# A change to a kernel

A Trainium2 kernel in raw Bass. Each change is traced through the code before it is run; then its result is given, and at the end why.

## The kernel

This version passes the check below. Parts that the changes do not touch are left out, as marked.

~~~python
from contextlib import ExitStack
import concourse.bass as bass
from concourse import mybir
F32, I32 = mybir.dt.float32, mybir.dt.int32
ALU, ACT, AX = mybir.AluOpType, mybir.ActivationFunctionType, mybir.AxisListType
P = 128
D = 256
KD = D // P
EXPERTS = 6
SLOTS = 18
WIN = P * SLOTS
SUBS = 3
SUB_SLOTS = SLOTS // SUBS
TILES = 12
STRETCH = P * TILES
PARTS = 2
SPAN_SLOTS = PARTS * TILES
SPAN = PARTS * STRETCH
PAIRS = SPAN_SLOTS // 2
FW = D + 2
# ... lines 21 to 25 left out
def gat_moe(nc, a, out):
    n_edges, edge_rows = a["n_edges"], 125
    nodes = a["x"].shape[0]
    blocks = nodes // P
    groups = blocks // 2
    spans = -(-n_edges // SPAN)
    stretches = spans * PARTS
    cols = spans * SPAN_SLOTS
    all_windows = -(-n_edges // WIN)
    assert spans % 2 == 0 and all_windows * SLOTS <= cols and all_windows * WIN <= spans * SPAN
    x_g = a["x"].rearrange("(g h p) c -> g p h c", h=2, p=P)
    out_g = out.rearrange("(g h p) c -> g p h c", h=2, p=P)
    feat = nc.dram_tensor("feat_table", [nodes, FW], F32, kind="Internal").ap()
    ps_table = nc.dram_tensor("ps_table", [nodes, FW], F32, kind="Internal").ap()
    ft_table = nc.dram_tensor("ft_table", [nodes, D], F32, kind="Internal").ap()
    pt_table = nc.dram_tensor("pt_table", [nodes, FW], F32, kind="Internal").ap()
    starts = nc.dram_tensor("window_starts", [1, blocks], I32, kind="Internal").ap()
    bases = nc.dram_tensor("stretch_bases", [1, stretches], I32, kind="Internal").ap()
    e_flat = nc.dram_tensor("e_flat", [spans * SPAN], F32, kind="Internal").ap()
    root = ExitStack()
    def tile(name, shape, dt=F32, on=root):
        return on.enter_context(nc.sbuf_tensor(name, shape, dt))
    def bank(name, on, shape=(P, 512)):
# ... lines 49 to 55 left out
    def load_window(engine, start, tiles, loaded):
        for to, of in tiles:
            engine.dma_start(to, of[bass.ds(start, WIN)].rearrange("(p k) -> p k", k=SLOTS)).then_inc(loaded, 16)
    with root:
        iota_i = tile("iota_i", [P, P], I32)
        iota = tile("iota", [P, P])
# ... lines 62 to 68 left out
        w_sign = tile("w_sign", [P, FW])
        b_fc = tile("b_fc", [P, D])
        rb2 = tile("rb2", [P, EXPERTS])
        w_st = tile("w_st", [P, KD, 2, FW])
        w_fc = tile("w_fc", [P, KD, D])
        base = tile("base", [P, stretches])
        node_of = tile("node_of", [P, stretches])
# ... lines 76 to 103 left out
        with ExitStack() as s:
# ... lines 105 to 131 left out
            with nc.Block() as block:
                @block.sync
                def _(sp):
                    sp.dma_start(dst_rows[:, :], a["dst"][0:n_edges].rearrange("(p c) -> p c", p=edge_rows)).then_inc(dst_in, 16)
                    sp.dma_start(w_attn[:, :], a["w_attn"].partition_broadcast(P)).then_inc(attn_in, 16)
                    for part in range(2):
                        sp.dma_start(w_st[:, :, part, 0:D],
                                     a["w_st"][:, part * D:(part + 1) * D].rearrange("(k p) n -> p k n", p=P)).then_inc(attn_in, 16)
                    sp.dma_start(w_fc[:, :, :], a["w_fc"].rearrange("(k p) n -> p k n", p=P)).then_inc(attn_in, 16)
                    sp.dma_start(begins[:, :], a["dst"][0:spans * SPAN].rearrange("(n r) -> r n", r=STRETCH)[0:1, :], allow_slow_non_contiguous=True).then_inc(begins_in, 16)
# ... lines 142 to 148 left out
                def _(gp):
                    gp.iota(block_base_i[:, :], [[P, blocks]], base=0, channel_multiplier=0).then_inc(counted, 1)
                    gp.iota(first_i[:, :], [[0, 1]], base=0, channel_multiplier=P).then_inc(counted, 1)
                    gp.iota(iota_i[:, :], [[1, P]], base=0, channel_multiplier=0).then_inc(counted, 1)
                    gp.iota(node_id_i[:, :], [[P, blocks]], base=0, channel_multiplier=1).then_inc(counted, 1)
# ... lines 154 to 157 left out
                    gp.memset(w_sign[:, D + 1:FW], -NEG_SLOPE)
# ... lines 159 to 165 left out
                    gp.indirect_dma_start(piece_row[:, :], None, a["dst"].rearrange("(r c) -> r c", c=PIECE),
                                          bass.IndirectOffsetOnAxis(ap=piece_i[:, :], axis=0)).then_inc(row_in, 16)
# ... lines 168 to 176 left out
                def _(dve):
# ... lines 178 to 180 left out
                    dve.tensor_copy(iota[:, :], iota_i[:, :])
# ... lines 182 to 186 left out
                    dve.tensor_tensor(below[:, :, :], last_f[:, :].unsqueeze(1).to_broadcast([edge_rows, blocks, pieces]),
                                      block_base[0:edge_rows, :].unsqueeze(2).to_broadcast([edge_rows, blocks, pieces]),
# ... lines 189 to 202 left out
                    for part in range(2):
                        for k in range(KD):
                            dve.scalar_tensor_tensor(unused[:, k, part, :], w_st[:, k, part, 0:D], 1.0, w_attn[:, :], ALU.mult, ALU.mult,
                                                     accum_out=w_st[:, k, part, D:D + 1]).then_inc(sign_ok, 1)
                    dve.wait_ge(sign_ok, 2 + 2 * KD)
                    dve.tensor_scalar(w_st[:, :, :, D + 1:FW], w_st[:, :, :, D:D + 1], -1.0, None, ALU.mult).then_inc(sign_ok, 1)
                    for part in range(2):
                        w_part = w_st[:, :, part, 0:D]
                        dve.tensor_tensor(w_part, w_part, w_abs[:, :].unsqueeze(1).to_broadcast([P, KD, D]), ALU.mult).then_inc(sign_ok, 1)
# ... lines 212 to 214 left out
                    dve.tensor_scalar(node_of[:, :], base_bank[:, 0:stretches], node_id[:, 0:1], None, ALU.add)
# ... lines 216 to 237 left out
        with ExitStack() as s:
# ... lines 239 to 241 left out
            proj = [tile(f"proj{l}", [P, 2, FW], F32, s) for l in range(lanes)]
# ... lines 243 to 247 left out
            product = [[bank(f"product{l}_{part}", s) for part in range(2)] for l in range(product_banks)]
# ... lines 249 to 252 left out
            def rows_of(table, r, l):
                return table[bass.ds((r * lanes + l) * P, P), :]
            def bank_free(l, banks):
                return banks if l >= banks else min(lanes + l - m for m in range(lanes) if m % banks == l % banks)
            with nc.Block() as block:
# ... lines 258 to 298 left out
                def _(pe):
# ... lines 300 to 307 left out
                    def project(r, l, first):
# ... lines 309 to 311 left out
                            pe.wait_ge(proj_ok, n + 1 - bank_free(l, product_banks))
                        for k in range(KD):
                            for part in range(2):
                                last = pe.matmul(product[l % product_banks][part][:, 0:FW], f_t[l][:, k, :], w_st[:, k, part, :],
                                                 start=k == 0, stop=k == KD - 1)
                        last.then_inc(product_ok, 1)
                    def step(r, first):
                        turn(r, 0, first)
                        for l in range(1, lanes):
                            turn(r, l, first)
                            project(r, l - 1, first)
                        project(r, lanes - 1, first)
                    step(0, True)
                    with pe.Fori(1, rounds) as r:
                        step(r, False)
                @block.scalar
                def _(act):
                    def copy_turned(r, l, first):
                        act.wait_ge(turned_ok, r * lanes + l + 1)
                        if not first:
                            act.wait_ge(proj_stored[l], 48 * r)
                        act.activation(f_t[l][:, :, :], turned[l % turn_banks][:, 0:D].rearrange("p (k n) -> p k n", k=KD), ACT.Copy).then_inc(ft_ok, 1)
                    def copy_product(r, l):
                        act.wait_ge(product_ok, r * lanes + l + 1)
                        for part in range(2):
                            last = act.activation(proj[l][:, part, :], product[l % product_banks][part][:, 0:FW], ACT.Copy)
                        last.then_inc(proj_ok, 1)
                        act.wait_ge(proj_ok, r * lanes + l + 1)
                        act.dma_start(rows_of(ps_table, r, l), proj[l][:, 0, :]).then_inc(proj_stored[l], 16)
                    def root(r):
                        act.wait_ge(var_ok, r + 1)
                        act.activation(std[:, :, :], std[:, :, :], ACT.Sqrt).then_inc(std_ok, 1)
                    def step(r, first, more):
                        copy_turned(r, 0, first)
                        for l in range(1, lanes):
                            copy_turned(r, l, first)
                            copy_product(r, l - 1)
                            if more and l == ROOT_AT:
                                root(r + 1)
                        copy_product(r, lanes - 1)
                    root(0)
                    step(0, True, True)
                    with act.Fori(1, rounds - 1) as r:
                        step(r, False, True)
                    step(rounds - 1, False, False)
                    for l in range(lanes):
                        act.wait_ge(proj_stored[l], 48 * rounds)
        node_terms = tile("node_terms", [P, blocks, 2])
        ring, z_ring = 12, 6
        HOT_FROM, HOT_SLOTS = 4, 3
        OPEN_AT, PART_AT = 14, (16, 20)
        SCORE_AT, HI_AT, LO_AT = 1, 2, (4, 7, 10)
# ... lines 364 to 370 stand in the diff
        with ExitStack() as s:
            idx = [tile(f"sc_idx{h}", [P, SPAN_SLOTS], I32, s) for h in range(2)]
            dst_cols = [tile(f"sc_dst{h}", [P, SPAN_SLOTS], I32, s) for h in range(2)]
            dst_row = [tile(f"sc_dst_row{h}", [P, SPAN], I32, s) for h in range(2)]
# ... lines 375 to 381 stand in the diff
            src_part = [tile(f"src_part{h}", [P, 2, SPAN_SLOTS], I32, s) for h in range(2)]
            weight = [tile(f"weight{h}", [P, SPAN_SLOTS], F32, s) for h in range(2)]
            lo_hot = [tile(f"lo_hot{h}", [P, SPAN_SLOTS, P], F32, s) for h in range(2)]
            hi_hot = [tile(f"hi_hot{h}", [P, SPAN_SLOTS, blocks], F32, s) for h in range(2)]
            ps_rows = [tile(f"ps_rows{r}", [P, FW], F32, s) for r in range(ring)]
            unused = [tile(f"sc_unused{r}", [P, FW], F32, s) for r in range(z_ring)]
            first_most = tile("first_most", [P, 1], F32, s)
            first_row = tile("first_row", [1, 1], F32, s)
            taken_off = tile("taken_off", [P, 1], F32, s)
# ... lines 391 to 396 stand in the diff
            open_ok, one_hot_ok, z_ok, dot_ok = (
                sem("sc_" + n, s) for n in ("open", "one_hot", "z", "dot"))
            part_ok, kept_ok, score_ok, exp_ok, hi_hot_ok, lo_hot_ok, added, taken_ok = (
                sem("sc_" + n, s) for n in ("part", "kept", "score", "exp", "hi_hot", "lo_hot", "added", "taken"))
            less_ok, weighed_ok, block_ok, block_kept, e_stored = (
                sem("sc_" + n, s) for n in ("less", "weighed", "block", "block_kept", "e_stored"))
            ft_loaded = [sem(f"sc_ft_loaded{j}", s) for j in range(FEATS)]
            feat_stored = [sem(f"sc_feat_stored{j}", s) for j in range(FEATS)]
            first_ok, first_turned = (sem("sc_" + n, s) for n in ("first", "first_turned"))
            def span_of(table, b):
                return table[bass.ds(b * SPAN, SPAN)].rearrange("(j p k) -> p j k", j=PARTS, k=TILES)
            def by_part(t):
                return t[:, :].rearrange("p (j k) -> p j k", j=PARTS)
            def feats(g):
                return range(FEATS) if not isinstance(g, int) or g < steps - 1 else range(blocks - FEATS * (steps - 1))
            with nc.Block() as block:
                @block.sync
                def _(sp):
                    def load_features(g, j, first):
                        if not first:
                            hold(sp, block_ok, FEATS * (g - 1) + j + 1)
                        sp.dma_start(ft_block[j][:, :, :], ft_table[bass.ds((FEATS * g + j) * P, P), :]).then_inc(ft_loaded[j], 16)
                    def store_scores(b):
                        hold(sp, score_ok, b + 1)
                        sp.dma_start(span_of(e_flat, b), e_all[:, bass.ds(b * SPAN_SLOTS, SPAN_SLOTS)].rearrange("p (j k) -> p j k", j=PARTS)).then_inc(e_stored, 16)
                    def step(g, first):
                        for h in range(2):
                            b = 2 * g + h
                            at = [sp.value_load(bases[0:1, bass.ds(PARTS * b + j, 1)], min_val=0, max_val=nodes - P) for j in range(PARTS)]
                            if not first:
                                hold(sp, dot_ok, STEP_SLOTS * g + SPAN_SLOTS * (h - 1))
                                hold(sp, part_ok, 2 * (b - 1))
                            sp.dma_start(by_part(idx[h]), span_of(a["src"], b)).then_inc(idx_in[h], 16)
                            sp.dma_start(by_part(dst_cols[h]), span_of(a["dst"], b)).then_inc(loaded[h], 16)
                            for j in range(PARTS):
                                sp.dma_start(pt_block[h][:, j, :], pt_table[bass.ds(at[j], P), :]).then_inc(loaded[h], 16)
                            sp.dma_start(dst_row[h][:, :], a["dst"][bass.ds(b * SPAN, SPAN)].partition_broadcast(P)).then_inc(loaded[h], 16)
                            for j in feats(g):
                                if (j > 0) == (h > 0):
                                    load_features(g, j, first)
                            if not first:
                                store_scores(b - 2)
                    step(0, True)
                    for to, of in late_loads:
                        sp.dma_start(to, of).then_inc(late_weights, 16)
                    with sp.Fori(1, steps - 1) as g:
                        step(g, False)
                    step(steps - 1, False)
                    for h in range(2):
                        store_scores(spans - 2 + h)
                    sp.wait_ge(e_stored, 16 * spans)
                @block.gpsimd
                def _(gp):
                    def step(g, first):
                        for q in range(STEP_SLOTS):
                            h, r, n = q // SPAN_SLOTS, q % ring, STEP_SLOTS * g + q
                            if q % SPAN_SLOTS == 0:
                                hold(gp, idx_in[h], 16 * (g + 1))
                            if q % 2 == 0 and (not first or q >= ring):
                                hold(gp, z_ok, n - ring + 2)
                            k = q % SPAN_SLOTS
                            gp.indirect_dma_start(ps_rows[r][:, :], None, ps_table,
                                                  bass.IndirectOffsetOnAxis(ap=idx[h][:, k:k + 1], axis=0)).then_inc(gathered[r // 2], 16)
                    step(0, True)
                    with gp.Fori(1, steps) as g:
                        step(g, False)
                @block.tensor
                def _(pe):
                    def add_exps(b, h, slots):
                        if slots[0] == 0:
                            pe.wait_ge(lo_hot_ok, 3 * (b + 1))
                            pe.wait_ge(weighed_ok, b + 1)
                        for k in slots:
                            ends = isinstance(b, int)
                            last = pe.matmul(node_sums[:, 0:blocks], lo_hot[h][:, k, :], hi_hot[h][:, k, :],
                                             start=ends and b == 0 and k == 0, stop=ends and b == spans - 1 and k == SPAN_SLOTS - 1,
                                             skip_group_check=True)
                        if slots[-1] == SPAN_SLOTS - 1:
# ... lines 475 to 482 stand in the diff
                    def first_maximum():
                        pe.wait_ge(first_ok, 1)
                        pe.wait_ge(block_kept, 2)
                        pe.transpose(block_bank[0:1, 0:P], first_most[:, :], ident[:, :]).then_inc(first_turned, 1)
                        pe.wait_ge(first_ok, 2)
                        pe.matmul(block_bank[:, P:P + 1], ones[0:1, :], first_row[:, :], start=True, stop=True).then_inc(first_turned, 1)
                    def step(g, first):
                        for q in range(STEP_SLOTS):
                            h, r, n = q // SPAN_SLOTS, q % z_ring, STEP_SLOTS * g + q
                            part, k = divmod(q % SPAN_SLOTS, TILES)
                            if q % SPAN_SLOTS == 0:
                                pe.wait_ge(loaded[h], 64 * (g + 1))
                            if k == 0:
# ... lines 496 to 502 stand in the diff
                            pe.matmul(pt_rows[r][:, 0:FW], ident[:, :], ps_rows[q % ring][:, :],
                                      start=False, stop=True).then_inc(z_ok, 1)
                            if first and q == FIRST_AT:
                                first_maximum()
                            if q in FEAT_AT and FEAT_AT.index(q) in feats(g):
                                if first and q > FIRST_AT:
                                    pe.wait_ge(taken_ok, 1)
                                block_features(g, FEAT_AT.index(q), first)
                            pair = q % SPAN_SLOTS // 2
                            if not first and q % 2 and pair >= HOT_FROM:
                                at = (pair - HOT_FROM) * HOT_SLOTS
                                add_exps(2 * g + h - 2, h, range(at, at + HOT_SLOTS))
                    step(0, True)
                    step(1, False)
                    with pe.Fori(2, steps - 1) as g:
                        step(g, False)
                    step(steps - 1, False)
                    for h in range(2):
                        add_exps(spans - 2 + h, h, range(SPAN_SLOTS))
                @block.scalar
                def _(act):
                    def exps(b, h):
                        act.wait_ge(less_ok, b + 1)
                        act.activation(weight[h][:, :], weight[h][:, :], ACT.Exp).then_inc(exp_ok, 1)
                    def weigh_rows(b, h, slots):
                        if slots[0] == 0:
                            act.wait_ge(exp_ok, b + 1)
                            act.wait_ge(hi_hot_ok, b + 1)
                        for k in slots:
                            last = act.activation(hi_hot[h][:, k, :], hi_hot[h][:, k, :], ACT.Copy, scale=weight[h][:, k:k + 1])
                        if slots[-1] == SPAN_SLOTS - 1:
                            last.then_inc(weighed_ok, 1)
                    def keep_features(g, j, first):
                        m = FEATS * g + j
                        act.wait_ge(block_ok, m + 1)
                        if not first:
                            act.wait_ge(feat_stored[j], 16 * g)
                        act.activation(feat_block[j][:, :], block_bank[:, 0:D], ACT.Copy).then_inc(block_kept, 1)
                        act.wait_ge(block_kept, m + 1)
                        act.dma_start(feat[bass.ds(m * P, P), 0:D], feat_block[j][:, :]).then_inc(feat_stored[j], 16)
                    def step(g, first):
                        for h in range(2):
                            if not (first and h == 0):
# ... lines 546 to 557 stand in the diff
                    step(steps - 1, False)
                    for j in range(FEATS):
                        act.wait_ge(feat_stored[j], 16 * (steps if j in feats(steps - 1) else steps - 1))
                    exps(spans - 1, 1)
                    weigh_rows(spans - 1, 1, range(SPAN_SLOTS))
                @block.vector
                def _(dve):
                    def dot(n, r):
                        dve.wait_ge(z_ok, n + 1)
                        dve.scalar_tensor_tensor(unused[r][:, :], pt_rows[r][:, 0:FW], 0.0, w_sign[:, :],
                                                 ALU.max, ALU.mult, accum_out=e_all[:, bass.ds(n, 1)]).then_inc(dot_ok, 1)
                    def open_span(g, h, first=False):
                        b = 2 * g + h
                        dve.wait_ge(idx_in[h], 16 * (g + 1))
                        dve.wait_ge(loaded[h], 64 * (g + 1))
                        dve.tensor_tensor(by_part(local[h]), by_part(dst_cols[h]),
                                          base[:, bass.ds(PARTS * b, PARTS)].unsqueeze(2).to_broadcast([P, PARTS, TILES]),
                                          ALU.subtract).then_inc(open_ok, 1)
                        if not first:
                            dve.wait_ge(lo_hot_ok, 3 * (b - 1))
# ... lines 578 to 609 stand in the diff
                        dve.wait_ge(score_ok, b + 1)
                        dve.scalar_tensor_tensor(weight[h][:, :], e_all[:, bass.ds(b * SPAN_SLOTS, SPAN_SLOTS)], taken_off[:, :],
                                                 limits[:, 1:2].to_broadcast([P, SPAN_SLOTS]), ALU.subtract, ALU.min).then_inc(less_ok, 1)
# ... lines 613 to 619 stand in the diff
                        dve.wait_ge(first_turned, 1)
                        dve.tensor_reduce(first_row[:, :], block_bank[0:1, 0:P], AX.X, ALU.max).then_inc(first_ok, 1)
                        dve.wait_ge(first_turned, 2)
                        dve.tensor_copy(taken_off[:, :], block_bank[:, P:P + 1]).then_inc(taken_ok, 1)
                    def step(g, first, more=True):
                        for q in range(STEP_SLOTS):
                            h, k, b = q // SPAN_SLOTS, q % SPAN_SLOTS, 2 * g + q // SPAN_SLOTS - 1
                            if more or h == 0:
                                if k == OPEN_AT:
                                    open_span(g + h, 1 - h, first and h == 0)
                                if k in PART_AT:
                                    one_hot_part(g + h, 1 - h, PART_AT.index(k))
                            dot(STEP_SLOTS * g + q, q % z_ring)
                            if first and h == 0:
                                continue
                            if k == SCORE_AT:
                                score(b, 1 - h)
# ... lines 637 to 646 stand in the diff
                    step(0, True)
                    step(1, False)
                    with dve.Fori(2, steps - 1) as g:
# ... lines 650 to 656 stand in the diff
            masked = lo_hot[0][:, :, :].rearrange("p k n -> p (k n)")[:, 0:cols]
            gaps = hi_hot[0][:, :, :].rearrange("p k n -> p (k n)")[:, 0:cols]
            extreme = at_least[0]
            turned_sb = tile("turned_sb", [1, 2], F32, s)
            verdict = tile("verdict", [P, 8], F32, s)
            rescale = tile("rescale", [P, 2], F32, s)
            total = tile("total", [P, blocks], F32, s)
            step_ok, found_ok, turned_ok, row_ok, spread_ok, off_ok, scale_ok, terms_ok, stored = (
                sem("j_" + n, s) for n in ("step", "found", "turned", "row", "spread", "off", "scale", "terms", "stored"))
            with nc.Block() as block:
                @block.vector
                def _(dve):
                    dve.tensor_tensor(masked, e_all[:, :], valid_all[:, :], ALU.mult).then_inc(step_ok, 1)
                    dve.tensor_scalar(gaps, valid_all[:, :], BIG, -BIG, ALU.mult, ALU.add).then_inc(step_ok, 1)
                    dve.tensor_reduce(extreme[:, 2:3], valid_all[:, :], AX.X, ALU.add)
                    dve.tensor_reduce(extreme[:, 0:1], e_all[:, :], AX.X, ALU.max).then_inc(found_ok, 1)
                    dve.wait_ge(step_ok, 2)
                    dve.tensor_tensor(masked, gaps, masked, ALU.subtract).then_inc(step_ok, 1)
                    dve.wait_ge(step_ok, 3)
                    dve.tensor_reduce(extreme[:, 1:2], masked, AX.X, ALU.max).then_inc(found_ok, 1)
                    dve.wait_ge(turned_ok, 1)
                    dve.tensor_reduce(turned_sb[:, :], pt_rows[0][0:1, 0:2 * P].rearrange("a (m n) -> a m n", m=2),
                                      AX.X, ALU.max).then_inc(row_ok, 1)
                    dve.wait_ge(spread_ok, 1)
                    dve.tensor_copy(shift[:, :], pt_rows[1][:, 0:3]).then_inc(step_ok, 1)
                    dve.wait_ge(step_ok, 4)
                    dve.tensor_tensor(rescale[:, 0:1], taken_off[:, :], shift[:, 0:1], ALU.subtract).then_inc(off_ok, 1)
                    dve.tensor_tensor(verdict[:, 0:1], shift[:, 0:1], shift[:, 1:2], ALU.add).then_inc(step_ok, 1)
                    dve.tensor_scalar(verdict[:, 1:2], shift[:, 2:3], float(n_edges), None, ALU.is_equal).then_inc(step_ok, 1)
                    dve.wait_ge(off_ok, 1)
                    dve.tensor_scalar(verdict[:, 2:3], rescale[:, 0:1], -RANGE_MAX, None, ALU.is_ge).then_inc(step_ok, 1)
                    dve.wait_ge(step_ok, 7)
                    dve.scalar_tensor_tensor(verdict[:, 3:4], verdict[:, 0:1], RANGE_MAX, verdict[:, 1:2],
                                             ALU.is_le, ALU.mult).then_inc(step_ok, 1)
                    dve.wait_ge(step_ok, 8)
                    dve.tensor_tensor(verdict[:, 4:5], verdict[:, 3:4], verdict[:, 2:3], ALU.mult).then_inc(step_ok, 1)
                    dve.wait_ge(step_ok, 9)
                    dve.scalar_tensor_tensor(fits[0:1, :], widest[:, :], float(WIN), verdict[0:1, 4:5], ALU.is_le, ALU.mult)
                    dve.wait_ge(scale_ok, 1)
                    dve.tensor_scalar(total[:, :], node_sums[:, 0:blocks], rescale[:, 1:2], 1e-37, ALU.mult, ALU.max).then_inc(step_ok, 1)
                    dve.wait_ge(step_ok, 10)
                    dve.reciprocal(node_terms[:, :, 1:2], total[:, :].unsqueeze(2)).then_inc(terms_ok, 1)
                    dve.tensor_copy(node_terms[:, :, 0:1], shift[:, 0:1].unsqueeze(1).to_broadcast([P, blocks, 1])).then_inc(terms_ok, 1)
                @block.scalar
                def _(act):
                    act.wait_ge(off_ok, 1)
                    act.activation(rescale[:, 1:2], rescale[:, 0:1], ACT.Exp).then_inc(scale_ok, 1)
                @block.sync
                def _(sp):
                    sp.wait_ge(terms_ok, 2)
                    sp.dma_start(feat[:, D:D + 2].rearrange("(b p) c -> p b c", p=P), node_terms[:, :, :]).then_inc(stored, 16)
# ... lines 708 to 710 left out
                def _(pe):
                    pe.wait_ge(found_ok, 2)
                    for m in range(2):
                        last = pe.transpose(pt_rows[0][0:1, m * P:(m + 1) * P], extreme[:, m:m + 1], ident[:, :])
                    last.then_inc(turned_ok, 1)
                    pe.matmul(pt_rows[1][:, 2:3], ones[:, :], extreme[:, 2:3], start=True, stop=True)
                    pe.wait_ge(row_ok, 1)
                    pe.matmul(pt_rows[1][:, 0:2], ones[0:1, :], turned_sb[:, :], start=True, stop=True).then_inc(spread_ok, 1)
        with ExitStack() as s:
# ... lines 720 to 722 left out
            ps_row = tile("any_ps", [P, FW], F32, s)
            pt_row = tile("any_pt", [P, FW], F32, s)
            z = tile("any_z", [P, FW], F32, s)
# ... lines 726 to 728 left out
            with nc.Block() as block:
# ... lines 730 to 741 left out
                def _(gp):
                    fit = gp.value_load(fits[0:1, 0:1], min_val=0, max_val=1)
                    with gp.If(fit == 0):
                        with gp.Fori(0, all_windows) as w:
                            hold(gp, loaded, 32 * (w + 1))
                            hold(gp, clamped, w + 2)
                            for k in range(SLOTS):
                                hold(gp, dot_ok, SLOTS * (w + 1) + k)
                                gp.indirect_dma_start(ps_row[:, :], None, ps_table,
                                                      bass.IndirectOffsetOnAxis(ap=idx[:, k:k + 1], axis=0)).then_inc(gathered, 16)
                                gp.indirect_dma_start(pt_row[:, :], None, pt_table,
                                                      bass.IndirectOffsetOnAxis(ap=dst_idx[:, k:k + 1], axis=0)).then_inc(gathered, 16)
                @block.vector
                def _(dve):
                    fit = dve.value_load(fits[0:1, 0:1], min_val=0, max_val=1)
                    with dve.If(fit == 0):
# ... lines 758 to 760 left out
                        with dve.Fori(0, all_windows) as w:
                            dve.wait_ge(loaded, 32 * (w + 1))
                            dve.tensor_scalar(valid_all[:, bass.ds(w * SLOTS, SLOTS)], dst_cols[:, :], float(nodes), None, ALU.is_lt)
                            dve.tensor_scalar(dst_idx[:, :], dst_cols[:, :], float(nodes - 1), None, ALU.min).then_inc(clamped, 1)
                            for k in range(SLOTS):
# ... lines 766 to 769 left out
                                dve.scalar_tensor_tensor(z[:, :], z[:, :], 0.0, w_sign[:, :], ALU.max, ALU.mult,
                                                         accum_out=e_all[:, bass.ds(w * SLOTS + k, 1)]).then_inc(dot_ok, 1)
                        dve.drain().then_inc(end_ok, 1)
                        dve.wait_ge(end_ok, 1)
                        whole = slice(0, all_windows * SLOTS)
# ... lines 775 to 778 left out
        with ExitStack() as s:
# ... lines 780 to 783 left out
            part = tile("any_part", [P, 1], F32, s)
# ... lines 785 to 789 left out
            with nc.Block() as block:
                @block.sync
                def _(sp):
                    fit = sp.value_load(fits[0:1, 0:1], min_val=0, max_val=1)
                    with sp.If(fit == 0):
                        def load(w):
                            sp.dma_start(src_row[:, :], a["src"][bass.ds(w * WIN, WIN)].partition_broadcast(P)).then_inc(loaded, 16)
                            sp.dma_start(e_row[:, :], e_flat[bass.ds(w * WIN, WIN)].partition_broadcast(P)).then_inc(loaded, 16)
# ... lines 798 to 816 left out
                def _(dve):
                    fit = dve.value_load(fits[0:1, 0:1], min_val=0, max_val=1)
                    with dve.If(fit == 0):
                        with dve.Fori(0, blocks) as b:
# ... lines 821 to 823 left out
                            with dve.Fori(0, all_windows) as w:
# ... lines 825 to 827 left out
                                dve.tensor_scalar(mine[:, :], src_row[:, :], node_id[:, bass.ds(b, 1)], None, ALU.is_equal).then_inc(went, 1)
# ... lines 829 to 834 left out
                                dve.tensor_reduce(part[:, :], e_row[:, :], AX.X, ALU.max).then_inc(went, 1)
                                dve.wait_ge(went, at + 5)
                                dve.tensor_tensor(most[:, :], most[:, :], part[:, :], ALU.max).then_inc(went, 1)
                            with dve.Fori(0, all_windows) as w:
# ... lines 839 to 841 left out
                                dve.tensor_scalar(mine[:, :], src_row[:, :], node_id[:, bass.ds(b, 1)], None, ALU.is_equal).then_inc(went, 1)
# ... lines 843 to 847 left out
                                dve.tensor_reduce(part[:, :], e_row[:, :], AX.X, ALU.add).then_inc(went, 1)
                                dve.wait_ge(went, at + 3)
                                dve.tensor_tensor(total[:, :], total[:, :], part[:, :], ALU.add).then_inc(went, 2)
# ... lines 851 to 854 left out
                            dve.tensor_copy(node_terms[:, bass.ds(b, 1), 0:1], most[:, :].unsqueeze(2)).then_inc(went, 1)
                            dve.reciprocal(node_terms[:, bass.ds(b, 1), 1:2], total[:, :].unsqueeze(2)).then_inc(went, 1)
                            hold(dve, went, close + 3)
        with ExitStack() as s:
# ... lines 859 to 863 left out
            f_rows = [tile(f"f_rows{h}", [P, SLOTS, FW], F32, s) for h in range(2)]
# ... lines 865 to 909 left out
            def x_rows(table, g):
                return table[bass.ds(g, 1), :, :, :].rearrange("a p h c -> (a p) h c")
# ... lines 912 to 915 left out
            def window_gather(gp, h, n, first, credit=0):
                hold(gp, loaded[h], 48 * (n + 1 - credit))
                for k in range(SLOTS):
                    if not first and k % SUB_SLOTS == 0:
                        hold(gp, used[h], SUBS * n - SUBS + k // SUB_SLOTS + 1)
                    gp.indirect_dma_start(f_rows[h][:, k, :], None, feat,
                                          bass.IndirectOffsetOnAxis(ap=idx[h][:, k:k + 1], axis=0)).then_inc(gathered[h], 16)
            def window_weights(dve, h, n, first, b, credit=0):
# ... lines 924 to 926 left out
                dve.tensor_scalar(local[h][:, :], dst_cols[h][:, :], block_base[:, bass.ds(b, 1)], None,
                                  ALU.subtract).then_inc(local_ok[h], 1)
                dve.wait_ge(gathered[h], SLOTS * 16 * (n + 1 - credit))
                dve.tensor_tensor(alpha[h][:, :].unsqueeze(2), e_cols[h][:, :].unsqueeze(2),
# ... lines 931 to 936 left out
            def window_alpha(dve, h, n):
                dve.wait_ge(exp_ok[h], n + 1)
                dve.tensor_tensor(alpha[h][:, :].unsqueeze(2), alpha[h][:, :].unsqueeze(2), f_rows[h][:, :, D + 1:D + 2],
                                  ALU.mult).then_inc(alpha_ok[h], 1)
                dve.wait_ge(alpha_ok[h], n + 1)
            def window_hot(dve, h, sub):
                for k in range(sub * SUB_SLOTS, (sub + 1) * SUB_SLOTS):
                    last = dve.tensor_scalar(alpha_hot[h][:, k, :], iota[:, :], local[h][:, k:k + 1], alpha[h][:, k:k + 1],
                                             ALU.is_equal, ALU.mult)
# ... lines 946 to 1000 left out
            def route_top(dve, m):
                at = ROUTE * m
                dve.wait_ge(logit_ok, m + 1)
                dve.tensor_tensor(logits[:, :, 0:EXPERTS], router_bank[:, 256:272].rearrange("p (h e) -> p h e", h=2)[:, :, 0:EXPERTS],
                                  rb2[:, :].unsqueeze(1).to_broadcast([P, 2, EXPERTS]), ALU.add).then_inc(route, 1)
# ... lines 1006 to 1009 left out
                dve.tensor_tensor(less_top[:, :, :], logits[:, :, :], top[:, :, 0:1].to_broadcast([P, 2, 8]), ALU.subtract).then_inc(route, 1)
# ... lines 1011 to 1013 left out
            def route_probs(dve, m):
# ... lines 1015 to 1020 left out
                dve.tensor_tensor(exps[:, :, :], exps[:, :, :], norm[:, :, 1:2].to_broadcast([P, 2, 8]), ALU.mult).then_inc(route, 1)
# ... lines 1022 to 1035 left out
            def route_shares(dve, m):
# ... lines 1037 to 1042 left out
                dve.tensor_tensor(pick[:, :, :, :].rearrange("p h t e -> p (h t) e"),
                                  top_f[:, :].unsqueeze(2).to_broadcast([P, 4, 8]),
                                  iota[:, 0:8].unsqueeze(1).to_broadcast([P, 4, 8]), ALU.is_equal).then_inc(share_ok, 1)
# ... lines 1046 to 1126 left out
            with nc.Block() as block:
                @block.sync
                def _(sp):
                    def by_windows():
                        def windows_of(g, first):
                            for h in range(2):
                                start = sp.value_load(starts[0:1, bass.ds(2 * g + h, 1)], min_val=0, max_val=n_edges)
# ... lines 1134 to 1415 left out
def layout(inputs):
# ... lines 1417 to 1421 left out
    more = -(-src.shape[0] // SPAN) * SPAN + WIN - src.shape[0]
# ... lines 1423 to 1456 left out
~~~

## The check

Each version is built for the chip and then run in the instruction-level simulator with its race detector on. The run must end, and the outputs must be finite and agree with the reference within bounds. A version can fail by a data race, a semaphore race, a deadlock, NaN or inf, wrong values, a read of memory that it has not written, or a refusal by the build. The simulator fills memory that was never written with NaN and refuses most reads of bytes that still belong to an earlier tile. The race detector takes semaphore waits and drains, with what follows from them, as order. Queue order serves between TensorE's matmuls and transposes, except in the row-tile case below; on another engine it does not order a compute instruction's write after an earlier compute instruction's read, whatever the distance. It also counts as data races, when nothing orders them, two engines on one PSUM bank and 32-partition quadrant, reads included; two matmuls from different row tiles of one tiling mode into one bank and quadrant; and two Pool instructions in which different Q7 cores both read or both write the same 16 partitions, the cores being counted from each operand's start partition. A wait on an engine's compute instruction covers its earlier compute instructions. Most reads of SBUF or PSUM bytes last written under another tensor's name are refused, padding included.

## Change 1, to the kernel above

~~~diff
--- before.py
+++ after.py
@@ -364,7 +364,8 @@
         steps = spans // 2
         STEP_SLOTS = 2 * SPAN_SLOTS
         FEATS = 3
-        FEAT_AT = (8, 22, 36)
+        FEAT_AT = (14, 19, 38)
+        FEATS_BY = 2
         FIRST_AT = SPAN_SLOTS + 5
         assert (PAIRS - HOT_FROM) * HOT_SLOTS == SPAN_SLOTS and STEP_SLOTS % ring == 0 and STEP_SLOTS % z_ring == 0
         assert FEATS * (steps - 1) < blocks <= FEATS * steps
@@ -375,7 +376,7 @@
             pt_block = [tile(f"pt_block{h}", [P, PARTS, FW], F32, s) for h in range(2)]
             ft_block = [tile(f"ft_block{j}", [P, KD, P], F32, s) for j in range(FEATS)]
             feat_block = [tile(f"feat_block{j}", [P, D], F32, s) for j in range(FEATS)]
-            one_hot = [tile(f"one_hot{h}", [P, SPAN], F32, s) for h in range(2)]
+            one_hot = [tile(f"one_hot{h}", [P, SPAN_SLOTS, P], F32, s) for h in range(2)]
             local = [tile(f"local{h}", [P, SPAN_SLOTS], F32, s) for h in range(2)]
             at_least = [tile(f"at_least{h}", [P, SPAN_SLOTS], F32, s) for h in range(2)]
             gap = [tile(f"sc_gap{h}", [P, SPAN_SLOTS], F32, s) for h in range(2)]
@@ -391,6 +392,7 @@
             pt_rows = [bank(f"pt_rows{r}", s) for r in range(z_ring)]
             node_sums = bank("node_sums", s)
             block_bank = bank("block_bank", s)
+            count_bank = block_bank[:, 512 - P:512]
             loaded = [sem(f"sc_loaded{h}", s) for h in range(2)]
             idx_in = [sem(f"sc_idx_in{h}", s) for h in range(2)]
             gathered = [sem(f"sc_gathered{r}", s) for r in range(ring // 2)]
@@ -475,8 +477,12 @@
                             last.then_inc(added, 1)
                     def block_features(g, j, first):
                         pe.wait_ge(ft_loaded[j], 16 * (g + 1))
-                        if not (first and j == 0):
+                        if first and j == 0:
+                            pe.wait_ge(open_ok, 1)
+                        else:
                             pe.wait_ge(block_kept, FEATS * g + j)
+                        if not (first and j < FEATS_BY):
+                            pe.wait_ge(lo_hot_ok, 3 * (2 * g + j // FEATS_BY))
                         for k in range(KD):
                             last = pe.matmul(block_bank[:, 0:D], ft_block[j][:, k, :], w_fc[:, k, :], start=k == 0, stop=k == KD - 1)
                         last.then_inc(block_ok, 1)
@@ -496,7 +502,7 @@
                                 pe.wait_ge(one_hot_ok, PARTS * (2 * g + h) + part + 1)
                             if not first or q >= z_ring:
                                 pe.wait_ge(dot_ok, n - z_ring + 1)
-                            pe.matmul(pt_rows[r][:, 0:FW], one_hot[h][:, part * STRETCH + k:(part + 1) * STRETCH:TILES],
+                            pe.matmul(pt_rows[r][:, 0:FW], one_hot[h][:, part * TILES + k, :],
                                       pt_block[h][:, part, :], start=True, stop=False)
                             if q % 2 == 0:
                                 pe.wait_ge(gathered[q % ring // 2], 32 * (STEP_SLOTS // ring * g + q // ring + 1))
@@ -546,12 +552,11 @@
                                 b = 2 * g + h - 1
                                 exps(b, 1 - h)
                                 weigh_rows(b, 1 - h, range(SPAN_SLOTS // 2))
-                            if FEATS - 1 in feats(g) or h == 0:
-                                keep_features(g, 2 * h, first)
                             if not (first and h == 0):
                                 weigh_rows(b, 1 - h, range(SPAN_SLOTS // 2, SPAN_SLOTS))
-                            if h == 0 and 1 in feats(g):
-                                keep_features(g, 1, first)
+                            for j in feats(g):
+                                if j // FEATS_BY == h:
+                                    keep_features(g, j, first)
                     step(0, True)
                     with act.Fori(1, steps - 1) as g:
                         step(g, False)
@@ -578,32 +583,33 @@
                         for part, op in ((0, ALU.logical_shift_right), (1, ALU.bitwise_and)):
                             dve.tensor_tensor(src_part[h][:, part, :], idx[h][:, :], shifts[:, part:part + 1].to_broadcast([P, SPAN_SLOTS]),
                                               op).then_inc(part_ok, 1)
-                        dve.wait_ge(open_ok, 3 * b + 1)
+                        dve.wait_ge(open_ok, 3 * b + 2)
                         dve.scalar_tensor_tensor(at_least[h][:, :], local[h][:, :], 0.0, ones[:, 0:SPAN_SLOTS],
                                                  ALU.is_ge, ALU.mult).then_inc(open_ok, 1)
-                        dve.wait_ge(open_ok, 3 * b + 2)
+                        dve.wait_ge(open_ok, 3 * b + 3)
                         dve.scalar_tensor_tensor(valid_all[:, bass.ds(b * SPAN_SLOTS, SPAN_SLOTS)], local[h][:, :], float(P),
                                                  at_least[h][:, :], ALU.is_lt, ALU.mult).then_inc(open_ok, 1)
-                        dve.wait_ge(open_ok, 3 * b + 3)
+                        dve.wait_ge(open_ok, 3 * b + 4)
                         dve.scalar_tensor_tensor(gap[h][:, :], valid_all[:, bass.ds(b * SPAN_SLOTS, SPAN_SLOTS)], 1.0,
                                                  limits[:, 0:1].to_broadcast([P, SPAN_SLOTS]), ALU.subtract, ALU.mult)
                     def one_hot_part(g, h, part):
-                        some = slice(part * STRETCH, (part + 1) * STRETCH)
-                        dve.tensor_tensor(one_hot[h][:, some], dst_row[h][:, some],
-                                          node_of[:, bass.ds(PARTS * (2 * g + h) + part, 1)].to_broadcast([P, STRETCH]),
-                                          ALU.is_equal).then_inc(one_hot_ok, 1)
+                        edges = slice(part * STRETCH, (part + 1) * STRETCH)
+                        dve.tensor_scalar(one_hot[h][:, part * TILES:(part + 1) * TILES, :],
+                                          dst_row[h][:, edges].rearrange("n (p k) -> n k p", k=TILES),
+                                          node_of[:, bass.ds(PARTS * (2 * g + h) + part, 1)], None, ALU.is_equal).then_inc(one_hot_ok, 1)
                     def score(b, h):
                         some = bass.ds(b * SPAN_SLOTS, SPAN_SLOTS)
                         dve.wait_ge(dot_ok, SPAN_SLOTS * (b + 1))
                         dve.tensor_tensor(e_all[:, some], e_all[:, some], valid_all[:, some], ALU.mult).then_inc(kept_ok, 1)
                         dve.wait_ge(kept_ok, b + 1)
                         dve.tensor_tensor(e_all[:, some], e_all[:, some], gap[h][:, :], ALU.add).then_inc(score_ok, 1)
-                    def hi_rows(b, h, first):
+                    def hi_rows(b, h, first, kept):
+                        dve.wait_ge(block_kept, kept)
                         dve.wait_ge(part_ok, 2 * b + 2)
                         if not first:
                             dve.wait_ge(added, b - 1)
                         dve.tensor_tensor(hi_hot[h][:, :, :], src_part[h][:, 0, :].unsqueeze(2).to_broadcast([P, SPAN_SLOTS, blocks]),
-                                          iota[:, 0:blocks].unsqueeze(1).to_broadcast([P, SPAN_SLOTS, blocks]),
+                                          count_bank[:, 0:blocks].unsqueeze(1).to_broadcast([P, SPAN_SLOTS, blocks]),
                                           ALU.is_equal).then_inc(hi_hot_ok, 1)
                     def less(b, h):
                         dve.wait_ge(taken_ok, 1)
@@ -613,7 +619,7 @@
                     def lo_rows(h, third):
                         some = slice(third * SPAN_SLOTS // 3, (third + 1) * SPAN_SLOTS // 3)
                         dve.tensor_tensor(lo_hot[h][:, some, :], src_part[h][:, 1, some].unsqueeze(2).to_broadcast([P, SPAN_SLOTS // 3, P]),
-                                          iota[:, :].unsqueeze(1).to_broadcast([P, SPAN_SLOTS // 3, P]), ALU.is_equal).then_inc(lo_hot_ok, 1)
+                                          count_bank.unsqueeze(1).to_broadcast([P, SPAN_SLOTS // 3, P]), ALU.is_equal).then_inc(lo_hot_ok, 1)
                     def first_maximum():
                         dve.wait_ge(score_ok, 1)
                         dve.tensor_reduce(first_most[:, :], e_all[:, 0:SPAN_SLOTS], AX.X, ALU.max).then_inc(first_ok, 1)
@@ -637,10 +643,12 @@
                                 if first:
                                     first_maximum()
                             if k == HI_AT:
-                                hi_rows(b, 1 - h, first or (isinstance(g, int) and g == 1 and h == 0))
+                                hi_rows(b, 1 - h, first or (isinstance(g, int) and g == 1 and h == 0), FEATS * g + h * FEATS_BY)
                                 less(b, 1 - h)
                             if k in LO_AT:
                                 lo_rows(1 - h, LO_AT.index(k))
+                    dve.tensor_copy(count_bank, iota[:, :]).then_inc(open_ok, 1)
+                    dve.wait_ge(open_ok, 1)
                     open_span(0, 0, True)
                     for part in range(PARTS):
                         one_hot_part(0, 0, part)
@@ -650,7 +658,7 @@
                         step(g, False)
                     step(steps - 1, False, False)
                     score(spans - 1, 1)
-                    hi_rows(spans - 1, 1, False)
+                    hi_rows(spans - 1, 1, False, blocks)
                     less(spans - 1, 1)
                     for third in range(3):
                         lo_rows(1, third)
~~~

### Trace

**Step 1, the hunks in order.**
- Constants: `FEAT_AT` becomes (14, 19, 38); `FEATS_BY = 2` is new.
- `one_hot{h}` goes from [P, 3072] to [P, 24, 128], the same 12288 bytes per partition.
- `count_bank` names columns 384 to 511 of PSUM tensor `block_bank`.
- PE `block_features`: new waits on `open_ok` and `lo_hot_ok`.
- PE `step`: the stationary operand is a contiguous row of `one_hot`.
- ACT `step`: `keep_features` moves behind both halves of `weigh_rows`, grouped by `j // FEATS_BY`.
- DVE `open_span`: waits on `open_ok` rise by one.
- `one_hot_part` becomes a `tensor_scalar`.
- `hi_rows` gets a wait on `block_kept`; it and `lo_rows` read `count_bank` instead of `iota`.
- DVE prologue: copy of `iota` into `count_bank`, with an increment and a wait; the final `hi_rows` call passes `blocks`.

**Step 2, one-hot layout.** Are the same edges selected? The old operand was `part * STRETCH + k : ... : TILES`, so column p held edge 12p+k of the part. The new input view `"n (p k) -> n k p", k=TILES` has shape [128, 12, 128], element (k, p) at 12p+k, written to slot part*12+k. PE reads `one_hot[h][:, part * TILES + k, :]`. For part 1, k=11, p=127 the source is 1536+1535=3071, the last element. The values agree.

The scalar is `node_of[:, bass.ds(..., 1)]`, an fp32 [P, 1] pointer; the int32 stream is converted to fp32, exact at node-id size. The Trainium skill's VectorE scalar-operand text allows this. No old-layout reader of `one_hot` remains in the printed block. Reuse: `one_hot[1]` for span 2g+1 is written at k=16 and k=20 of h=0, after the dots of span 2g-1, whose `z_ok` waits cover the PE reads.

**Step 3, open_ok counts.** The copy gives 1. Span b then adds local, at_least and valid: after local the count is 1+3b+1 = 3b+2, then 3b+3, then 3b+4. The three waits match these exactly, for b=0 (2, 3, 4) and b=10 (32, 33, 34). The other waiters are PE's `wait_ge(open_ok, 1)` and DVE's own right after the copy, both met by the copy alone. All increments are DVE's and serialized at these points.

**Step 4, who writes `count_bank`, and does it survive?** The copy writes all 128 fp32 columns on all partitions; `wait_ge(open_ok, 1)` orders DVE's later reads. Writes of PSUM by VectorE in a 4-byte dtype are legal. PE later writes `block_bank[:, 0:D]` with start=True, plus columns 0 to 128 in `first_maximum`. Could start=True wipe columns 384 up? The skill's PSUM page says it clears only the written bits over the bank; unwritten bytes keep their data. The readers are on DVE, not accumulating matmuls, so the bits do not matter. `hi_rows` and `lo_rows` each have one PSUM input, the other in SBUF: legal. If `blocks` ≤ 128 (as `iota` already demanded) the slice fits.

**Step 5, bank conflicts with PE and ACT.** DVE now reads this bank at q=2, 4, 7, 10 and q=26, 28, 31, 34 of a step. Can PE or ACT be in it?
- Step 0, j=0: PE waits for the copy; DVE has no reads before q=25. j=1 waits `block_kept` ≥ 1.
- Step 0, h=1: at q=25 `first_maximum` runs. PE waits `block_kept` ≥ 2 and `first_ok`; DVE waits `first_turned` 1, then 2. `hi_rows` then waits `block_kept` ≥ 0+2.
- Step 0, j=2: PE waits `lo_hot_ok` ≥ 3*(0+1)=3, the third `lo_rows` at q=34.
- Step 5: h=0 `hi_rows` waits `block_kept` ≥ 15, so feature 14 was read by ACT. After q=10, `lo_hot_ok` is 30, and j=0, 1 wait for 3*10=30. At q=26 DVE waits 17. After q=34 the count is 33; j=2 waits 3*(10+1)=33. Step 6 starts at 18.
- Tail: `hi_rows(spans - 1, ...)` waits `blocks`, so every feature has been kept.
ACT reads only between `block_ok` and its `block_kept` increment, intervals inside those excluded. Waiting on a later DVE instruction covers its earlier reads. Every pairing is ordered.

**Step 6, can the new waits form a cycle?** In step 0, PE reaches q=29 with `dot_ok` ≥ 24 needed; DVE has done 26 dots before it stops in `first_maximum`. PE's q=14 and q=19 features precede, and ACT keeps j=0, 1 in h=0 with no exps in front. At q=38 PE waits for lo rows at DVE q=34, whose z was supplied already.

In a middle step, ACT h=0 first needs `less_ok` 2g and `hi_hot_ok` 2g, from DVE q=2, which needs `block_kept` 3g, from ACT's previous half. Then it keeps j=0 (PE q=14) and j=1 (PE q=19). PE at q=14 needs DVE only to q=10. DVE q=26 needs 3g+2, which PE q=19 and ACT supply; PE needs only `dot_ok` 48g+14 for q=19. ACT h=1 then gets `less_ok` 2g+1 and keeps j=2. `add_exps` at q=9 needs `weighed_ok` 2g-1, given in the prior h=1; at q=33 it needs 2g, given before ACT's h=0 keeps. No circle.

Loads: feature j=1 is loaded by SP after `dot_ok` ≥ 48g, true once DVE ends step g-1, and `block_ok` 3(g-1)+2. Also supplied.

**Step 7, last step.** `feats(steps - 1)` has blocks-3(steps-1) members. DVE h=1 there waits `block_kept` ≥ 3(steps-1)+2. With 2 or 3 members this is reached. With exactly 1, only 3(steps-1)+1 increments exist and DVE would wait for ever. Which case holds depends on `blocks` mod 3. The input sizes are not printed; the code shows only that blocks is even and within the assert. The case is therefore a residual risk, not a traced fault. The final wait for `blocks` is satisfied in any case.

**Step 8, ACT reorder and space.** `keep_features` still runs m = 3g, 3g+1, 3g+2 in order, so `wait_ge(block_kept, m + 1)` stays exact, and `feat_stored[j]` ≥ 16g is unchanged. `weigh_rows` in two adjacent halves alters no order that PE relies on. SBUF size is unchanged, and PSUM remains 6+2 = 8 banks.

**Step 9, weighing.** Layout, counts and bank exclusion all close. The riskiest new access is DVE's read of `count_bank` beside PE's feature matmuls; `pe.wait_ge(lo_hot_ok, 3 * (2 * g + j // FEATS_BY))` and `dve.wait_ge(block_kept, kept)` close it from both sides. The remaining doubt is a deadlock if blocks leaves remainder 1 on division by 3. The forecast is a pass.

Verdict before the run: it passes the check (chance of passing: 87 in 100).

### Result

The version passed the check. It also gave the right result on a Trainium2 chip.

## Why change 1 passed

A near version failed with a data race:

~~~text
PsumBankConflict: PSUM bank conflict (core 0): PE WRITE(block_bank) and the earlier DVE READ(block_bank) both use PSUM bank 7, partitions 0-31, and nothing orders them: the earlier instruction is DVE instruction #415 and engine PE is only synchronized with DVE instructions through #409.
Prior Instruction I-3204 : DVE TensorTensor out=[dt.float32@lo_hot0_set+2048:[[3072, 128], [1, 1024]]] in=[dt.int32@src_part0_set+40:[[48, 128], [1, 8], [0, 128]], dt.float32@block_bank_set+384:[[512, 128], [0, 8], [1, 128]]] op=AluOpType.is_equal  update:S[sc_lo_hot]++1
[cut]
~~~

From that version to this one (the hunks that bear on the fault; one other is left out):

~~~diff
--- before.py
+++ after.py
@@ -365,5 +365,6 @@
         STEP_SLOTS = 2 * SPAN_SLOTS
         FEATS = 3
-        FEAT_AT = (8, 22, 36)
+        FEAT_AT = (14, 19, 38)
+        FEATS_BY = 2
         FIRST_AT = SPAN_SLOTS + 5
         assert (PAIRS - HOT_FROM) * HOT_SLOTS == SPAN_SLOTS and STEP_SLOTS % ring == 0 and STEP_SLOTS % z_ring == 0
@@ -477,6 +478,10 @@
                     def block_features(g, j, first):
                         pe.wait_ge(ft_loaded[j], 16 * (g + 1))
-                        if not (first and j == 0):
+                        if first and j == 0:
+                            pe.wait_ge(open_ok, 1)
+                        else:
                             pe.wait_ge(block_kept, FEATS * g + j)
+                        if not (first and j < FEATS_BY):
+                            pe.wait_ge(lo_hot_ok, 3 * (2 * g + j // FEATS_BY))
                         for k in range(KD):
                             last = pe.matmul(block_bank[:, 0:D], ft_block[j][:, k, :], w_fc[:, k, :], start=k == 0, stop=k == KD - 1)
@@ -600,5 +604,6 @@
                         dve.wait_ge(kept_ok, b + 1)
                         dve.tensor_tensor(e_all[:, some], e_all[:, some], gap[h][:, :], ALU.add).then_inc(score_ok, 1)
-                    def hi_rows(b, h, first):
+                    def hi_rows(b, h, first, kept):
+                        dve.wait_ge(block_kept, kept)
                         dve.wait_ge(part_ok, 2 * b + 2)
                         if not first:
@@ -639,5 +644,5 @@
                                     first_maximum()
                             if k == HI_AT:
-                                hi_rows(b, 1 - h, first or (isinstance(g, int) and g == 1 and h == 0))
+                                hi_rows(b, 1 - h, first or (isinstance(g, int) and g == 1 and h == 0), FEATS * g + h * FEATS_BY)
                                 less(b, 1 - h)
                             if k in LO_AT:
@@ -654,5 +659,5 @@
                     step(steps - 1, False, False)
                     score(spans - 1, 1)
-                    hi_rows(spans - 1, 1, False)
+                    hi_rows(spans - 1, 1, False, blocks)
                     less(spans - 1, 1)
                     for third in range(3):
~~~

After the change, `hi_rows` and `lo_rows` read columns 384 to 511 of `block_bank` while PE writes columns 0 to 255 of it. Disjoint columns do not help: the Trainium skill's PSUM page says two engines must be kept apart per bank and quadrant, and the message names bank 7, partitions 0-31.

The near version shows the gap. Its DVE read has output `lo_hot0_set+2048` and input `src_part0_set+40`, so slots 16 to 23: the third `lo_rows` of an even span, issued at q=34. PE's j=2 feature stood at q=36, where its wait on `dot_ok` covers only the dot of q=30. Likely #409 is that dot: then follow dot 31, a `lo_rows`, dots 32, 33 and 34, and the `lo_rows` #415. The count fits; the trip is not named, likely step 0.

In the passing version `pe.wait_ge(lo_hot_ok, 3 * (2 * g + j // FEATS_BY))` makes j=2 wait for 3 in step 0, which is that very instruction's increment. The opposite direction, a DVE read beside a matmul or ACT's read, is closed by `dve.wait_ge(block_kept, kept)`, with 3g at q=2, 3g+2 at q=26 and `blocks` at the tail. `FEAT_AT = (14, 19, 38)` puts each feature after the last `lo_rows` of its half, at q=10 or q=34, so the waits form no circle.

The trace in hindsight. The forecast was right. Step 5 decided it by checking both directions of the bank's use; step 6 showed that the new waits can be met. Recounted: 15 and 30 for the first half of step 5, 17 and 33 for the second, `dot_ok` 48g+14 at q=19, and `open_ok` 32, 33, 34 for span 10. Step 7 left a deadlock open for a last step with one feature, since the input sizes are not printed. The pass settles that these inputs do not leave that case: DVE's wait for 3(steps-1)+2 was met.

To carry over. When a constant is moved into spare columns of a PSUM bank that another engine still writes, check waits in both directions for every reader and writer of that bank and quadrant, and place the writer's turn after the reader's last use so that the waits can be met.
